# A change to a kernel

A Trainium2 kernel in Tile. Each change is traced through the code before it is run; then its result is given, and at the end why.

## The inputs

From the reference program:

~~~python
kernel_name = 'mk_adj_seq_d2_adj_256_48dfc1'
~~~

The reference program's inputs, by name, type and shape:

~~~text
x: float32 [64, 256, 256]
adj: int32 [64, 256, 256]
L0_gnn_W1: float32 [256, 256]
L0_gnn_a1: float32 [512, 1]
L0_gnn_W2: float32 [256, 256]
L0_gnn_a2: float32 [512, 1]
L0_gnn_w_ff1: float32 [256, 1024]
L0_gnn_b_ff1: float32 [1024]
L0_gnn_w_ff2: float32 [1024, 256]
L0_gnn_b_ff2: float32 [256]
L0_gnn_g_ln1: float32 [256]
L0_gnn_b_ln1: float32 [256]
L0_gnn_g_ln2: float32 [256]
L0_gnn_b_ln2: float32 [256]
L1_gnn_Wq: float32 [256, 256]
L1_gnn_bq: float32 [256]
L1_gnn_Wk: float32 [256, 256]
L1_gnn_bk: float32 [256]
L1_gnn_Wv: float32 [4, 256, 256]
L1_gnn_bv: float32 [4, 256]
L1_gnn_Wo: float32 [256, 256]
L1_gnn_bo: float32 [256]
L1_gnn_W1: float32 [256, 1024]
L1_gnn_b1: float32 [1024]
L1_gnn_W2: float32 [1024, 256]
L1_gnn_b2: float32 [256]
L1_gnn_g1: float32 [256]
L1_gnn_beta1: float32 [256]
L1_gnn_g2: float32 [256]
L1_gnn_beta2: float32 [256]
~~~

## The kernel

This version passes the check below. Parts that the changes do not touch are left out, as marked.

~~~python
import math
from contextlib import ExitStack
import concourse.bass as bass
import concourse.tile as tile
from concourse import mybir
from concourse.masks import make_identity
from concourse._compat import with_exitstack
F32 = mybir.dt.float32
I32 = mybir.dt.int32
AF = mybir.ActivationFunctionType
ALU = mybir.AluOpType
AX = mybir.AxisListType
PSUM = bass.MemoryType.PSUM
P = 128
NEG = -9000000000000000.0
ALPHA = 0.2
# ... lines 17 to 26 left out
):
    nc = tc.nc
    B, N, F = x.shape
    FF = g_wf1.shape[1]
    NR = t_Wv.shape[0]
    H = 8
    DH = F // H
    KB = F // P
    FB = FF // P
    NB = N // P
    G = 2
    T = G * NB
    TN = G * N
    HPB = P // DH
    assert F == 256 and N == 256 and TN == 512 and DH == 32
    const = ctx.enter_context(tc.tile_pool(name="gconst", bufs=1))
    io = ctx.enter_context(tc.tile_pool(name="gio", bufs=2))
    work = ctx.enter_context(tc.tile_pool(name="gwork", bufs=2))
    psum = ctx.enter_context(tc.tile_pool(name="gpsum", bufs=1, space=PSUM))
    ctx.enter_context(nc.allow_non_contiguous_dma(reason="vectors, once"))
    def bank(name):
        return psum.tile([P, 512], F32, tag="g", name=name, bufs=3)
# ... lines 49 to 80 left out
        wt = work.tile([P, KB, F], F32, tag="h1", name=f"{name}wt", bufs=1)
# ... lines 82 to 98 left out
    wf1, wf2 = weight(g_wf1, "wf1"), weight(g_wf2, "wf2")
    bf1 = column(g_bf1, "bf1")
    lg1, lb1 = column(g_g1, "lg1"), column(g_b1, "lb1")
    lg2, lb2 = column(g_g2, "lg2"), column(g_b2, "lb2")
    rg1, rb1, rg2, rb2 = row(g_g1, "rg1"), row(g_b1, "rb1"), row(g_g2, "rg2"), row(g_b2, "rb2")
    rbf2, rbo, rbt2 = row(g_bf2, "rbf2"), row(t_bo, "rbo"), row(t_b2, "rbt2")
    wq, wk, wo = weight(t_Wq, "wq"), weight(t_Wk, "wk"), weight(t_Wo, "wo")
    bq, bk = column(t_bq, "bq"), column(t_bk, "bk")
# ... lines 107 to 111 left out
    b1 = column(t_b1, "b1")
    lg3, lb3 = column(t_g1, "lg3"), column(t_be1, "lb3")
    rg3, rb3, rg4, rb4 = row(t_g1, "rg3"), row(t_be1, "rb3"), row(t_g2, "rg4"), row(t_be2, "rb4")
# ... lines 115 to 117 left out
    def to_features(src, name, scale=None, shift=None):
        dst = work.tile([P, KB, TN], F32, tag="hT", name=name, bufs=3)
        for k in range(KB):
            ps = bank(f"{name}p{k}")
            for t in range(T):
                nc.tensor.transpose(ps[:, t * P:(t + 1) * P], src[:, t, k * P:(k + 1) * P], ident)
            if scale is None:
                nc.vector.tensor_copy(dst[:, k, :], ps)
            else:
                nc.vector.tensor_scalar(dst[:, k, :], ps, scale[:, k:k + 1], shift[:, k:k + 1],
                                        op0=ALU.mult, op1=ALU.add)
        return dst
    def adjacency(u, af):
        aT, off = [], []
# ... lines 132 to 137 left out
            a = work.tile([P, NB * N], F32, tag="aT", name=f"aT{u}_{b}", bufs=4)
# ... lines 139 to 147 left out
        rows = bank(f"rows{name}")
        for k in range(KB):
            nc.tensor.matmul(rows, wa[:, k, :], hT[:, k, :], start=(k == 0), stop=(k == KB - 1))
        wh = work.tile([P, T, F + 1], F32, tag="wh", name=f"wh{name}")
# ... lines 152 to 164 left out
        rz = work.tile([P, T], F32, tag="rz", name=f"rz{name}")
# ... lines 166 to 179 left out
    def add_blocks(u, name, y, res, b, lhs, rhs, n):
        ps = bank(f"{name}{u}_{b}")
        for i in range(NB):
            t = b * NB + i
            for k in range(n):
                nc.tensor.matmul(ps[:, i * F:(i + 1) * F], lhs(t, k), rhs(b, k),
                                 start=(k == 0), stop=(k == n - 1))
        bt = slice(b * NB, (b + 1) * NB)
        nc.vector.tensor_tensor(y[:, bt, :].rearrange("p t f -> p (t f)"), ps,
                                res[:, bt, :].rearrange("p t f -> p (t f)"), ALU.add)
    def normed(u, l, y):
        st = work.tile([P, T, 6], F32, tag="st", name=f"st{u}_{l}")
        mv = work.tile([P, T, 2], F32, tag="mv", name=f"mv{u}_{l}")
        ve = work.tile([P, T], F32, tag="ve", name=f"ve{u}_{l}")
        rs = work.tile([P, T], F32, tag="rs", name=f"rs{u}_{l}")
        for t in range(T):
            nc.vector.bn_stats(st[:, t, :], y[:, t, :])
            nc.vector.bn_aggr(mv[:, t, :], st[:, t, :])
        nc.vector.tensor_scalar(ve, mv[:, :, 1], EPS, None, op0=ALU.add)
        nc.gpsimd.tensor_tensor(rs, ve, mhalf, ALU.pow)
        for t in range(T):
            nc.vector.tensor_scalar(y[:, t, :], y[:, t, :], mv[:, t, 0:1], rs[:, t:t + 1],
                                    op0=ALU.subtract, op1=ALU.mult)
        return y
    def affine(u, l, xn, g, b):
        r = work.tile([P, T, F], F32, tag="res", name=f"res{u}_{l}")
        nc.gpsimd.tensor_mul(r, xn, g[:, None, :].to_broadcast([P, T, F]))
        nc.gpsimd.tensor_add(r, r, b[:, None, :].to_broadcast([P, T, F]))
        return r
    def feed_forward(u, l, hT, wi, bi, func, wo_, res):
        h1 = work.tile([P, FB, TN], F32, tag="h1", name=f"h1{u}_{l}", bufs=1)
# ... lines 211 to 221 left out
    def attention(u, hT, aT):
        qk = []
# ... lines 224 to 232 left out
        q, k_ = qk
# ... lines 234 to 245 left out
        def weighted(b, h):
            m, a = divmod(h, HPB)
            hp = slice(a * DH, (a + 1) * DH)
# ... lines 249 to 258 left out
            for i in range(NB):
                nc.scalar.activation(e[:, i, :], ps[:, i, :], AF.Exp, bias=nm[:, 0, i:i + 1],
                                     scale=isd, accum_out=nm[:, 1, i:i + 1])
# ... lines 262 to 264 left out
        def applied(b, h, e, po):
            m, a = divmod(h, HPB)
            hp = slice(a * DH, (a + 1) * DH)
# ... lines 268 to 295 left out
    with tc.For_i(0, B // G, 1) as at:
        u = "g"
        xs, af = load(at)
        aT, off = adjacency(u, af)
        hT = to_features(xs, f"xT{u}")
        att, whs = gat_weighted(u, 0, hT, gat1, off)
        hT = work.tile([P, KB, TN], F32, tag="hT", name=f"gT{u}", bufs=3)
# ... lines 303 to 318 left out
        hT = to_features(xn, f"h1T{u}", lg1, lb1)
# ... lines 320 to 322 left out
        hT = to_features(xn, f"h2T{u}", lg2, lb2)
# ... lines 324 to 330 left out
        hT = to_features(xn, f"h3T{u}", lg3, lb3)
# ... lines 332 to 344 left out
):
    nc = tc.nc
    B, N, F = x.shape
    FF = g_wf1.shape[1]
    H = 8
    DH = F // H
    KB = F // P
    FB = FF // P
    NB = N // P
    G = 2
    T = G * NB
    TN = G * N
    NG = B // G
    HPB = P // DH
    WX = F + 4
    WH = F + 2
    assert F == 256 and N == 256 and TN == 512 and DH == 32
    const = ctx.enter_context(tc.tile_pool(name="const", bufs=1))
    io = ctx.enter_context(tc.tile_pool(name="io", bufs=2))
    work = ctx.enter_context(tc.tile_pool(name="work", bufs=2))
    psum = ctx.enter_context(tc.tile_pool(name="psum", bufs=1, space=PSUM))
    ctx.enter_context(nc.allow_non_contiguous_dma(reason="vectors, once"))
    def bank(name):
        return psum.tile([P, 512], F32, tag="g", name=name, bufs=6)
    Q = P // 32
    def load_x(u):
        xq = io.tile([P, KB, TN], F32, tag="xq", name=f"xq{u}", bufs=1)
        xu = x[G * u:G * (u + 1)].rearrange("b (n r) (k q c) -> q k r (b n) c", r=32, k=KB, c=32)
        for q in range(Q):
            for k in range(KB):
                nc.sync.dma_start(xq[q * 32:(q + 1) * 32, k, :].rearrange("r (n c) -> r n c", c=32), xu[q, k])
        g[u].update(xq=xq)
    def load_rows(u):
        y = io.tile([P, T, F], F32, tag="y", name=f"y{u}", bufs=4)
        nc.sync.dma_start(y, x[G * u:G * (u + 1)].rearrange("b (c p) f -> p (b c) f", p=P))
        g[u].update(y=y)
    def load_adjacency(u):
        aq = io.tile([P, T, N], I32, tag="aq", name=f"aq{u}", bufs=1)
        au = adj[G * u:G * (u + 1)].rearrange("b (n r) (j q c) -> q b r j n c", r=32, j=NB, c=32)
        for q in range(Q):
            for b in range(G):
                nc.sync.dma_start(
                    aq[q * 32:(q + 1) * 32, b * NB:(b + 1) * NB, :].rearrange("r j (n c) -> r j n c", c=32),
                    au[q, b])
        g[u].update(aq=aq)
    def load_first():
        h1 = work.tile([P, FB, TN], F32, tag="h1", name="first", bufs=1)
# ... lines 392 to 405 left out
    lowg = const.tile([P, T], F32, name="lowg")
# ... lines 407 to 414 left out
    def columns(vs, name, queue, tag):
        ns = [v.shape[0] // P for v in vs]
        rows = work.tile([P, KB, TN], F32, tag=tag, name=f"{name}r", bufs=1)[:, 0, 0:P]
        t = const.tile([P, sum(ns)], F32, name=name)
        at, views = 0, []
# ... lines 420 to 423 left out
        ps = bank(f"{name}p")
# ... lines 425 to 433 left out
    def gat_weights():
        w1s = work.tile([P, KB, F], F32, tag="hT", name="gw1")
        nc.scalar.dma_start(w1s, g_W1.rearrange("(c p) f -> p c f", p=P))
        w2e = work.tile([P, KB, WX], F32, tag="wh", name="gw2e")
# ... lines 438 to 466 left out
    wf1, wf2 = weight(g_wf1, "wf1"), weight(g_wf2, "wf2")
    lg1, lb1, bf1, lg2, lb2, bq, bk, lg3, lb3, b1 = columns(
        (g_g1, g_b1, g_bf1, g_g2, g_b2, t_bq, t_bk, t_g1, t_be1, t_b1), "cols", nc.scalar, "q")
    rg1, rb1, rg2, rb2 = row(g_g1, "rg1"), row(g_b1, "rb1"), row(g_g2, "rg2"), row(g_b2, "rb2")
    wq, wk, wo = weight(t_Wq, "wq"), weight(t_Wk, "wk"), weight(t_Wo, "wo")
# ... lines 472 to 478 left out
    rg3, rb3, rg4, rb4 = row(t_g1, "rg3"), row(t_be1, "rb3"), row(t_g2, "rg4"), row(t_be2, "rb4")
    def seven(w, name):
        h = FF // 2
        a11, a12, a21, a22 = (w[:, k, o * h:(o + 1) * h] for o in range(2) for k in range(2))
        s1, s2, s4 = (const.tile([P, h], F32, name=f"{name}s{n}") for n in (1, 2, 4))
# ... lines 484 to 487 left out
        return a11, a12, a22, s1, s2, a21, s4
    def seven_out(w, name):
        h = F // 2
        b11, b12, b21, b22 = (w[:, k * FB // 2:(k + 1) * FB // 2, o * h:(o + 1) * h]
                              for k in range(2) for o in range(2))
        t1, t2, t4 = (const.tile([P, FB // 2, h], F32, name=f"{name}t{n}") for n in (1, 2, 4))
        nc.gpsimd.tensor_tensor(t1, b12, b11, ALU.subtract)
        nc.gpsimd.tensor_tensor(t2, b22, t1, ALU.subtract)
        nc.gpsimd.tensor_tensor(t4, b21, t2, ALU.subtract)
        nc.gpsimd.tensor_tensor(b12, b22, b12, ALU.subtract)
        return b11, b21, b22, t1, t2, b12, t4
    def shifted(w, blocks, shift, bias, name):
        ps = bank(f"{name}sp{blocks[0]}")
        for f in blocks:
            for k in range(KB):
                nc.tensor.matmul(ps[:, f:f + 1], w[:, k, f * P:(f + 1) * P], shift[:, k:k + 1],
                                 start=(k == 0), stop=(k == KB - 1))
        fs = slice(blocks[0], blocks[-1] + 1)
        nc.vector.tensor_tensor(bias[:, fs], bias[:, fs], ps[:, fs], ALU.add)
# ... lines 507 to 519 stand in the diff
            scaled(w, lg2)
        yield
        ps = bank("rbvp")
        for k in range(KB):
            nc.tensor.matmul(ps, lb2[:, k:k + 1].to_broadcast([P, P]), wv[:, k].rearrange("p r f -> p (r f)"),
                             start=(k == 0), stop=(k == KB - 1))
        nc.vector.tensor_tensor(rbv, rbv, ps, ALU.add)
        scaled(wv.rearrange("p c r f -> p c (r f)"), lg2)
        shifted(w1, range(FB // 2), lb3, b1, "b1")
        yield
        shifted(w1, range(FB // 2, FB), lb3, b1, "b1")
        scaled(w1, lg3)
        w1s.extend(seven(w1, "w1"))
        w2s.extend(seven_out(w2, "w2"))
        yield
    fold = folding()
    rows = work.tile([P, T, 2 * F], F32, tag="v", name="rows", bufs=1)
    for n, (rb, v) in enumerate(((rb1, g_bf2), (rb2, t_bo), (rb3, t_b2))):
        nc.gpsimd.tensor_add(rb, rb, row(v, None, rows[:, n, :F]))
    mark = {}
    def behind(*names):
        stack = ExitStack()
        for n in names:
            stack.enter_context(tc.issue_after(mark[n].ins))
        return stack
    def to_features(src, name):
        dst = work.tile([P, KB, TN], F32, tag="hT", name=name)
        for k in range(KB):
            ps = bank(f"{name}p{k}")
            for t in range(T):
                nc.tensor.transpose(ps[:, t * P:(t + 1) * P], src[:, t, k * P:(k + 1) * P], ident)
            (nc.vector.tensor_copy if k else nc.scalar.copy)(dst[:, k, :], ps)
        return [dst[:, k] for k in range(KB)]
    def adjacency(u, aq):
        aT = work.tile([P, T, N], I32, tag="aT", name=f"aT{u}")
        nc.vector.transpose(aT.rearrange("p t n -> p (t n)"), aq.rearrange("p t n -> p (t n)"))
        return aT
    def normed_features(u, l, xn, natural=False, queues=(nc.sync,)):
        yt = work.tile([P, Q, KB, T, 32], F32, tag="yt", name=f"yt{u}_{l}", bufs=1)
# ... lines 559 to 563 left out
            hT = work.tile([P, KB, TN], F32, tag="hT", name=f"hT{u}_{l}")
# ... lines 565 to 570 left out
        hT = work.tile([P, Q, KB, T, 32], F32, tag="hT", name=f"hT{u}_{l}")
# ... lines 572 to 581 left out
    def early_first(z):
        d = g[z]
        d["aT"] = work.tile([P, T, N], I32, tag="aT", name=f"aT{z}")
        for b in range(G):
# ... lines 586 to 590 left out
            nc.scalar.copy(d["aT"][:, b * NB:(b + 1) * NB, :].rearrange("p t n -> p (t n)"), ps)
        d["xT"] = to_features(d["y"], f"xT{z}")
    def checked(u, aq):
        a = aq.rearrange("p t n -> p (t n)")
        nc.vector.scalar_tensor_tensor(a, a, 1.0, a, op0=ALU.subtract, op1=ALU.mult,
                                       accum_out=other[:, u:u + 1])
    def projected(u, hT, blocks, xp):
        if xp is None:
            xp = work.tile([P, T, WX], F32, tag="wh", name=f"xp{u}")
        for t in blocks:
            ps = bank(f"xpp{u}_{t}")
# ... lines 602 to 604 left out
            nc.scalar.copy(xp[:, t, :], ps[:, :WX])
        return xp
    def score_rows(u, l, wh, c):
        rows = bank(f"rows{u}_{l}")
        for t in range(T):
# ... lines 610 to 637 stand in the diff
        for t in blocks:
            b, i = divmod(t, NB)
            ps = bank(f"hpp{u}_{t}")
            for j in range(NB):
                nc.tensor.matmul(ps[:, :WH], s[:, b * NB + j, i * P:(i + 1) * P],
                                 xp[:, b * NB + j, :WH], start=(j == 0), stop=(j == NB - 1))
            nc.scalar.copy(hp[:, t, :WH], ps[:, :WH])
        return hp
    def add_blocks(u, name, y, b, lhs, rhs, n):
        ps = bank(f"{name}{u}_{b}")
        for i in range(NB):
            t = b * NB + i
            for k in range(n):
                nc.tensor.matmul(ps[:, i * F:(i + 1) * F], lhs(t, k), rhs(b, k),
                                 start=(k == 0), stop=(k == n - 1))
        yb = y[:, b * NB:(b + 1) * NB, :].rearrange("p t f -> p (t f)")
        mark["summed"] = nc.vector.tensor_tensor(yb, ps, yb, ALU.add)
    def normed(u, l, y, blocks=range(T)):
        applied_norm(y, *norm(u, l, y, blocks))
# ... lines 657 to 663 stand in the diff
        for t in blocks:
            nc.vector.bn_stats(st[:, t, :], y[:, t, :])
            nc.vector.bn_aggr(mv[:, t, :], st[:, t, :])
        nc.gpsimd.tensor_scalar(rs[:, bt], mv[:, bt, 1], EPS, 0.0, op0=ALU.add, op1=ALU.add)
        nc.gpsimd.tensor_tensor(rs[:, bt], rs[:, bt], mhalf[:, bt], ALU.pow)
        if l == 3:
            nc.gpsimd.tensor_add(high[:, bt], high[:, bt], mv[:, bt, 0])
        return blocks, mv, rs, nm
    def applied_norm(y, blocks, mv, rs, nm):
        bt = slice(blocks[0], blocks[0] + len(blocks))
        nc.vector.scalar_tensor_tensor(nm[:, bt], mv[:, bt, 0], -1.0, rs[:, bt],
                                       op0=ALU.mult, op1=ALU.mult)
        for t in blocks:
            mark["normed"] = nc.scalar.activation(y[:, t, :], y[:, t, :], AF.Identity,
                                                  bias=nm[:, t:t + 1], scale=rs[:, t:t + 1])
    def affine(y, g_, b_):
        nc.vector.tensor_mul(y, y, g_[:, None, :].to_broadcast(list(y.shape)))
        nc.vector.tensor_add(y, y, b_[:, None, :].to_broadcast(list(y.shape)))
    def hidden_seven(u, l, hT, w, bi, func, h1, tt):
        a11, a12, a22, s1, s2, s3, s4 = w
        quarter = [[hT[k][:, b * NB:(b + 1) * NB] for b in range(G)] for k in range(KB)]
        def moving(n):
            return tt[:, n * N:(n + 1) * N].rearrange("p (t a r) -> p t a r", t=NB, r=32)
        def sub(n, x_, y_):
            nc.vector.tensor_tensor(moving(n), x_, y_, ALU.subtract)
        sub(0, quarter[0][1], quarter[0][0])
        sub(1, quarter[1][1], moving(0))
        sub(2, quarter[1][1], quarter[0][1])
        sub(3, quarter[1][0], moving(1))
        halves = range(2)
        one, two = ([None, None] for _ in halves)
        def out(h, o, b):
            f = o * FB // 2 + 2 * h
            return h1[:, f:f + 2, b * N:(b + 1) * N]
        def product(ps, h, w_, m, first):
            for i in range(2):
                f = 2 * h + i
                nc.tensor.matmul(ps[:, i * N:(i + 1) * N], w_[:, f * P:(f + 1) * P], m,
                                 start=first and i == 0, stop=True,
                                 skip_group_check=True)
        def pair(ps):
            return ps.rearrange("p (f n) -> p f n", f=2)
        def copied(h, o, b, ps):
            mark["copied"] = nc.scalar.copy(out(h, o, b), pair(ps))
        def added(h, o, b):
            mark["added"] = nc.vector.tensor_tensor(out(h, o, b), pair(one[h]), out(h, o, b), ALU.add)
        def done(h, o, b, ps=None):
            for i in range(2):
                f = o * FB // 2 + 2 * h + i
                y = h1[:, f, b * N:(b + 1) * N]
                nc.scalar.activation(y, y if ps is None else ps[:, i * N:(i + 1) * N], func,
                                     bias=bi[:, f:f + 1])
        def step(name):
            n, h = name[0], "ab".index(name[1])
            if n == "2":
                two[h] = bank(f"h1b{u}_{l}_{h}")
                product(two[h], h, a12, quarter[1][0], True)
                copied(h, 0, 0, two[h])
            elif n == "1":
                one[h] = bank(f"h1a{u}_{l}_{h}")
                product(one[h], h, a11, quarter[0][0], True)
                added(h, 0, 0)
            elif n == "5":
                product(two[h], h, s1, moving(0), True)
                copied(h, 1, 1, two[h])
                mark["fifth"] = mark["copied"]
            elif n == "3":
                product(two[h], h, s4, quarter[1][1], False)
                copied(h, 0, 1, two[h])
            elif n == "6":
                product(one[h], h, s2, moving(1), False)
                added(h, 0, 1)
            elif n == "r":
                for f in range(2 * h, 2 * h + 2):
                    nc.scalar.activation(h1[:, f, :], h1[:, f, :], func, bias=bi[:, f:f + 1])
            elif n == "7":
                product(one[h], h, s3, moving(2), False)
                added(h, 1, 1)
            elif n == "s":
                done(h, 1, 1)
            else:
                product(one[h], h, a22, moving(3), False)
                done(h, 1, 0, one[h])
        def steps(names):
# ... lines 748 to 822 stand in the diff
        wvf = wv.rearrange("p c r f -> p c (r f)")
        for t in blocks:
            ps = bank(f"vp{u}_{t}")
            for k in range(KB):
                nc.tensor.matmul(ps, hT[k][:, t * P:(t + 1) * P], wvf[:, k, :],
                                 start=(k == 0), stop=(k == KB - 1))
            nc.vector.tensor_tensor(v[:, t, :], ps, rbv, ALU.add)
        return v
    isd = 1.0 / math.sqrt(DH)
    def weighted(u, b, m, q, k_, aT):
        n = f"{u}_{b}_{m}"
        ps = [bank(f"sp{n}_{a}") for a in range(HPB)]
        for j in range(NB):
            j0 = b * N + j * P
            for a in range(HPB):
                hp = slice(a * DH, (a + 1) * DH)
                nc.tensor.matmul(ps[a][:, j * N:(j + 1) * N], k_[hp, m, j0:j0 + P],
                                 q[hp, m, b * N:(b + 1) * N], start=True, stop=True)
        e = work.tile([P, HPB, NB * N], F32, tag="e", name=f"e{n}")
        ea = work.tile([P, HPB, NB * N], F32, tag="ea", name=f"ea{n}")
# ... lines 843 to 845 left out
        return b, m, ab, e, ea
    def masked(b, m, ab, e, ea, pairs=(0, 2)):
        for a in pairs:
            nc.vector.tensor_tensor(ea[:, a:a + 2, :], e[:, a:a + 2, :],
                                    ab[:, None, :].to_broadcast([P, 2, NB * N]), ALU.mult)
    def node_sums(b, m, ab, e, ea):
        es = work.tile([P, HPB, N], F32, tag="es", name=f"es_{b}_{m}")
        mark[f"summed{b * KB + m}"] = nc.vector.tensor_add(es, e[:, :, 0:N], e[:, :, N:2 * N])
        return e, ea, es
    def applied(b, m, v, e, ea, es, po, zo):
        terms = [(j, v[:, b * NB + j, r * F + m * P:r * F + (m + 1) * P], w)
                 for r, w in ((0, e), (1, ea)) for j in range(NB)]
        for n, (j, vs, w) in enumerate(terms):
            for a in range(HPB):
                hp = slice(a * DH, (a + 1) * DH)
                nc.tensor.matmul(po[hp, m * N:(m + 1) * N], vs[:, hp], w[:, a, j * N:(j + 1) * N],
                                 start=(n == 0), stop=(n == len(terms) - 1))
        for a in range(HPB):
# ... lines 864 to 870 stand in the diff
        nc.gpsimd.tensor_add(low, low, rq)
        nc.vector.transpose(rz.rearrange("p (n r) -> p n r", r=32),
                            rq[:, :, None].to_broadcast([P, KB * N // 32, 32]))
        mark[f"divided{b}"] = nc.vector.tensor_tensor(
            oT[:, :, b * N:(b + 1) * N], po.rearrange("p (m n) -> p m n", m=KB),
            rz.rearrange("p (m n) -> p m n", m=KB), ALU.mult)
    def early(z):
        d = g[z]
        xT = work.tile([P, KB, TN], F32, tag="hT", name=f"xT{z}")
        nc.vector.transpose(xT.rearrange("p k n -> p (k n)"), d["xq"].rearrange("p k n -> p (k n)"))
        d["xT"] = [xT[:, k] for k in range(KB)]
    def early_adjacency(z):
        g[z]["aT"] = adjacency(z, g[z]["aq"])
# ... lines 884 to 931 stand in the diff
        affine(y[:, bt, :], rg4, rb4)
        b = slice(G * u + bt.start // NB, G * u + bt.stop // NB)
        nc.sync.dma_start(out[b].rearrange("b (c p) f -> p (b c) f", p=P), y[:, bt, :])
    def finish(u, y, b):
        normed(u, 3, y, range(b * NB, (b + 1) * NB))
        stored(u, y, slice(b * NB, (b + 1) * NB))
    def first_hidden(x_):
        X = g[x_]
        hT = X["hT"]
        if x_ == 0:
            hT = [h.rearrange("p (t a r) -> p t a r", t=T, r=32) for h in hT]
        X["h1"] = work.tile([P, FB, TN], F32, tag="h1", name=f"h1{x_}_0", bufs=1)
        tt = work.tile([P, Q, KB, T, 32], F32, tag="yt", name=f"tt{x_}_0", bufs=1)
        return hidden_seven(x_, 0, hT, wf1s, bf1, AF.Relu, X["h1"],
                            tt.rearrange("p q k t r -> p (q k t r)"))
    def piece():
        if left:
# ... lines 949 to 957 stand in the diff
        def scores(n):
            e[n] = weighted(y_, *quads[n], q, k_, Y["aT"])
        def masks(n, *pairs):
            masked(*e[n], *pairs)
        def totals(n):
            e[n] = node_sums(*e[n])
        def sums(n):
            b, m = quads[n]
            if m == 0:
                acc[b] = [psum.tile([P, 512], F32, tag=t_, name=f"{t_}{y_}_{b}") for t_ in ("po", "zo")]
# ... lines 968 to 974 stand in the diff
        def first(names, ends=0):
            if X:
                steps(names)
# ... lines 978 to 988 stand in the diff
            steps = first_hidden(x_) if X else None
            scores(1)
            if Z:
                early(z)
            masks(1)
            totals(1)
            piece()
            sums(0)
            first("2a 1a 5a", 1)
            scores(2)
            sums(1)
            shares(0)
            first("3a 6a", 1)
            masks(2, (0,))
            first("2b 1b")
            masks(2, (2,))
            first("5b 7a 3b ra 6b")
            totals(2)
            first("4a 7b")
            scores(3)
# ... lines 1009 to 1109 stand in the diff
        affine(g[0]["y"], rg1, rb1)
        load_x(2)
# ... lines 1112 to 1120 stand in the diff
        for u in range(NG):
            turn(u, u + 1, u + 2)
    c = work.tile([P, 4], F32, tag="mv", name="checks")
    for n, v in enumerate((low, lowg, high, other)):
        nc.vector.tensor_reduce(c[:, n:n + 1], v, AX.X, ALU.add)
    s = work.tile([P, 1], F32, tag="ve", name="checked")
    nc.vector.tensor_reduce(s, c[:, 0:3], AX.X, ALU.add)
# ... lines 1128 to 1130 left out
    nc.vector.tensor_tensor(good[:, 0:1], good[:, 0:1], good[:, 1:2], ALU.mult)
    ps = bank("goodp")
    nc.tensor.matmul(ps[:1, :1], good[:, 0:1], ones[:, 0:1], start=True, stop=True)
    nc.vector.tensor_scalar(bad, ps[:1, :1], -1.0, float(P), op0=ALU.mult, op1=ALU.add)
# ... lines 1135 to 1150 left out
def kernel(**inputs):
# ... lines 1152 to 1156 left out
    for name in _INS:
        a = _np.ascontiguousarray(inputs[name])
        arrays[f"in_{name}_dram"] = a
        args.append(nc.dram_tensor(f"in_{name}_dram", a.shape, mybir.dt.from_np(a.dtype), kind="ExternalInput").ap())
    shape = inputs["x"].shape
    args.append(nc.dram_tensor("out_0_dram", shape, F32, kind="ExternalOutput").ap())
# ... lines 1163 to 1166 left out
~~~

## The check

Each version is built for the chip and then run in the instruction-level simulator with its race detector on. The run must end, and the outputs must be finite and agree with the reference within bounds. A version can fail by a data race, a semaphore race, a deadlock, NaN or inf, wrong values, a read of memory that it has not written, or a refusal by the build. The simulator fills memory that was never written with NaN and refuses most reads of bytes that still belong to an earlier tile. Tile gives a tile its slot at its first write; tiles of one tag take their slots in the order in which the code first writes them, while other ready work may be reordered; a deadlock over slots is found when the kernel is built. The race detector takes semaphore waits and drains, with what follows from them, as order. Queue order serves between TensorE's matmuls and transposes, except in the row-tile case below; on another engine it does not order a compute instruction's write after an earlier compute instruction's read, whatever the distance. It also counts as data races, when nothing orders them, two engines on one PSUM bank and 32-partition quadrant, reads included; two matmuls from different row tiles of one tiling mode into one bank and quadrant; and two Pool instructions in which different Q7 cores both read or both write the same 16 partitions, the cores being counted from each operand's start partition. A wait on an engine's compute instruction covers its earlier compute instructions. Most reads of SBUF or PSUM bytes last written under another tensor's name are refused, padding included.

## Change 1, to the kernel above

~~~diff
--- before.py
+++ after.py
@@ -507,13 +507,14 @@
     def scaled(w, scale):
         for k in range(KB):
             nc.gpsimd.tensor_scalar(w[:, k], w[:, k], scale[:, k:k + 1], 1.0, op0=ALU.mult, op1=ALU.mult)
-    wf1s, w1s, w2s = [], [], []
+    wf1s, wf2s, w1s, w2s = [], [], [], []
     def folding():
         shifted(wf1, range(FB // 2), lb1, bf1, "bf1")
         yield
         shifted(wf1, range(FB // 2, FB), lb1, bf1, "bf1")
         scaled(wf1, lg1)
         wf1s.extend(seven(wf1, "wf1"))
+        wf2s.extend(seven_out(wf2, "wf2"))
         yield
         for w, bias, name in ((wq, bq, "bq"), (wk, bk, "bk")):
             shifted(w, range(KB), lb2, bias, name)
@@ -610,28 +611,37 @@
             nc.tensor.transpose(rows[:, t * P:(t + 1) * P],
                                 wh[:, t, c:c + 1].to_broadcast([P, P]), ident)
         return rows
-    def gat_softmax(u, l, wh, rows, c, aT):
-        name = f"{u}_{l}"
-        s = (work.tile([P, T, N], F32, tag="s", name=f"s{name}", bufs=1) if u > 1 else
-             work.tile([P, 2 * T, N], F32, tag="e", name=f"s{name}")[:, :T])
-        z = work.tile([P, T], F32, tag="z", name=f"z{name}")
-        for b in range(G):
+    class Softmax:
+        def __init__(s, u, l, wh, rows, c):
+            s.u, s.wh, s.rows, s.c = u, wh, rows, c
+            s.s = (work.tile([P, T, N], F32, tag="s", name=f"s{u}_{l}", bufs=1) if u > 1 else
+                   work.tile([P, 2 * T, N], F32, tag="e", name=f"s{u}_{l}")[:, :T])
+            s.z = work.tile([P, T], F32, tag="z", name=f"z{u}_{l}")
+        def block(s, b):
+            return s.s[:, b * NB:(b + 1) * NB, :].rearrange("p t n -> p (t n)")
+        def scores(s, b):
             for t in range(b * NB, (b + 1) * NB):
-                nc.scalar.activation(s[:, t, :], rows[:, b * N:(b + 1) * N], AF.Identity,
-                                     bias=wh[:, t, c:c + 1])
-            sb = s[:, b * NB:(b + 1) * NB, :].rearrange("p t n -> p (t n)")
-            nc.vector.scalar_tensor_tensor(sb, sb, ALPHA, sb, op0=ALU.mult, op1=ALU.max)
-            nc.scalar.activation(sb, sb, AF.Exp)
+                nc.scalar.activation(s.s[:, t, :], s.rows[:, b * N:(b + 1) * N], AF.Identity,
+                                     bias=s.wh[:, t, s.c:s.c + 1])
+            nc.vector.scalar_tensor_tensor(s.block(b), s.block(b), ALPHA, s.block(b), op0=ALU.mult, op1=ALU.max)
+        def exp(s, b):
+            nc.scalar.activation(s.block(b), s.block(b), AF.Exp)
+        def masks(s, b):
             for t in range(b * NB, (b + 1) * NB):
-                nc.vector.scalar_tensor_tensor(s[:, t, :], s[:, t, :], 1.0, aT[:, t, :],
-                                               op0=ALU.mult, op1=ALU.mult,
-                                               accum_out=z[:, t:t + 1])
-        nc.vector.reciprocal(z, z)
-        nc.gpsimd.tensor_add(lowg, lowg, z)
-        return s, z
-    def scaled_rows(wh, z, w):
-        for t in range(T):
-            mark["scaled"] = nc.scalar.activation(wh[:, t, :w], wh[:, t, :w], AF.Copy, scale=z[:, t:t + 1])
+                nc.vector.scalar_tensor_tensor(s.s[:, t, :], s.s[:, t, :], 1.0, g[s.u]["aT"][:, t, :],
+                                               op0=ALU.mult, op1=ALU.mult, accum_out=s.z[:, t:t + 1])
+        def shares(s):
+            nc.vector.reciprocal(s.z, s.z)
+            nc.gpsimd.tensor_add(lowg, lowg, s.z)
+        def all(s):
+            for b in range(G):
+                s.scores(b)
+                s.exp(b)
+                s.masks(b)
+            s.shares()
+        def scaled(s, w):
+            for t in range(T):
+                nc.scalar.activation(s.wh[:, t, :w], s.wh[:, t, :w], AF.Copy, scale=s.z[:, t:t + 1])
     def gat_first(u, s, xp, hp=None, blocks=range(T)):
         if hp is None:
             hp = work.tile([P, T, WX], F32, tag="wh", name=f"hp{u}")
@@ -657,7 +667,7 @@
     def norm(u, l, y, blocks=range(T)):
         n, t0 = f"{u}_{l}_{blocks[0]}", blocks[0]
         bt = slice(t0, t0 + len(blocks))
-        st = work.tile([P, T, 6], F32, tag="st", name=f"st{n}")
+        st = work.tile([P, T, 6], F32, tag="st", name=f"st{n}", bufs=1)
         mv = work.tile([P, T, 2], F32, tag="mv", name=f"mv{n}")
         rs = work.tile([P, T], F32, tag="rs", name=f"rs{n}")
         nm = work.tile([P, T], F32, tag="nm", name=f"nm{n}")
@@ -748,75 +758,55 @@
             for name in names.split():
                 step(name)
         return steps
-    def hidden_out_block(u, l, y, h1, wo_, t):
-        b, i = divmod(t, NB)
-        if i == 0:
-            hidden_ps[u, l] = bank(f"yfp{l}_{u}_{b}")
-        ps = hidden_ps[u, l]
-        for k in range(FB):
-            nc.tensor.matmul(ps[:, i * F:(i + 1) * F], h1[:, k, t * P:(t + 1) * P], wo_[:, k, :],
-                             start=(k == 0), stop=(k == FB - 1))
-        if i == NB - 1:
-            yb = y[:, b * NB:(b + 1) * NB, :].rearrange("p t f -> p (t f)")
-            nc.vector.tensor_tensor(yb, ps, yb, ALU.add)
-    def hidden_out_seven(u, l, y, h1, w, s1, s2, s3, s4):
-        b11, b21, b22, t1, t2, t3, t4 = w
-        K2, F2 = FB // 2, F // 2
-        a11, a12, a21, a22 = (h1[:, k * K2:(k + 1) * K2, b * N:(b + 1) * N]
-                              for b in range(2) for k in range(2))
-        nc.vector.tensor_tensor(s1, a21, a22, ALU.add)
-        nc.vector.tensor_tensor(s2, s1, a11, ALU.subtract)
-        nc.vector.tensor_tensor(s4, a12, s2, ALU.subtract)
-        mark["quarters"] = nc.vector.tensor_tensor(s3, a11, a21, ALU.subtract)
-        def product(ps, a, w_, first):
+    class HiddenOut:
+        def __init__(s, u, l, y, h1, w, sums):
+            K2 = FB // 2
+            s.n, s.y, s.w, s.s = f"{l}_{u}", y, w, sums
+            s.a = [h1[:, k * K2:(k + 1) * K2, b * N:(b + 1) * N] for b in range(2) for k in range(2)]
+            s.ps = {}
+        def sums(s, *which):
+            a11, a12, a21, a22 = s.a
+            s1, s2, s3, s4 = s.s
+            for n in which:
+                o, x_, y_, op = ((s1, a21, a22, ALU.add), (s2, s1, a11, ALU.subtract),
+                                 (s3, a11, a21, ALU.subtract), (s4, a12, s2, ALU.subtract))[n - 1]
+                mark["quarters"] = nc.vector.tensor_tensor(o, x_, y_, op)
+        def product(s, n):
+            b11, b21, b22, t1, t2, t3, t4 = s.w
+            K2, F2 = FB // 2, F // 2
+            if n in (1, 2, 5):
+                s.ps[n] = bank(f"yf{n}_{s.n}")
+            for old, new in ((1, 6), (6, 7), (7, 4), (5, 3)):
+                if n == new:
+                    s.ps[n] = s.ps[old]
+            a, w_ = {1: (s.a[0], b11), 2: (s.a[1], b21), 5: (s.s[0], t1), 6: (s.s[1], t2),
+                     3: (s.s[3], b22), 7: (s.s[2], t3), 4: (s.a[3], t4)}[n]
             for i in range(NB):
                 for k in range(K2):
-                    nc.tensor.matmul(ps[:, i * F2:(i + 1) * F2], a[:, k, i * P:(i + 1) * P], w_[:, k, :],
-                                     start=first and i == 0 and k == 0, stop=True, skip_group_check=True)
-        def added(b, o, ps):
-            yq = y[:, b * NB:(b + 1) * NB, o * F2:(o + 1) * F2]
-            nc.vector.tensor_tensor(yq, ps[:, :F].rearrange("p (i f) -> p i f", i=NB), yq, ALU.add)
-        n = f"{l}_{u}"
-        one = bank(f"yf1{n}")
-        product(one, a11, b11, True)
-        added(0, 0, one)
-        yield
-        two = bank(f"yf3{n}")
-        product(two, s1, t1, True)
-        added(1, 1, two)
-        yield
-        ps = bank(f"yf2{n}")
-        product(ps, a12, b21, True)
-        added(0, 0, ps)
-        yield
-        product(one, s2, t2, False)
-        added(0, 1, one)
-        yield
-        product(two, s4, b22, False)
-        added(0, 1, two)
-        yield
-        product(one, s3, t3, False)
-        added(1, 1, one)
-        yield
-        product(one, a22, t4, False)
-        added(1, 0, one)
-        yield
-    hidden_ps = {}
-    def hidden_out(u, l, y, h1, wo_):
-        for t in range(T):
-            hidden_out_block(u, l, y, h1, wo_, t)
-    def queries_keys(u, hT):
-        qk = []
-        for w, c, name in ((wq, bq, "q"), (wk, bk, "k")):
-            d = work.tile([P, KB, TN], F32, tag=name, name=f"{name}{u}", bufs=1)
-            for m in range(KB):
-                ps = bank(f"{name}p{u}_{m}")
-                for k in range(KB):
-                    nc.tensor.matmul(ps, w[:, k, m * P:(m + 1) * P], hT[k],
-                                     start=(k == 0), stop=(k == KB - 1))
-                nc.scalar.activation(d[:, m, :], ps, AF.Identity, bias=c[:, m:m + 1])
-            qk.append(d)
-        return qk
+                    nc.tensor.matmul(s.ps[n][:, i * F2:(i + 1) * F2], a[:, k, i * P:(i + 1) * P], w_[:, k, :],
+                                     start=n in (1, 2, 5) and i == 0 and k == 0, stop=True,
+                                     skip_group_check=True)
+        def add(s, n):
+            b, o = {1: (0, 0), 2: (0, 0), 5: (1, 1), 6: (0, 1), 3: (0, 1), 7: (1, 1), 4: (1, 0)}[n]
+            F2 = F // 2
+            yq = s.y[:, b * NB:(b + 1) * NB, o * F2:(o + 1) * F2]
+            nc.vector.tensor_tensor(yq, s.ps[n][:, :F].rearrange("p (i f) -> p i f", i=NB), yq, ALU.add)
+        def __call__(s, *which):
+            for n in which:
+                s.product(n)
+                s.add(n)
+    def out_sums(u, l):
+        return [work.tile([P, HPB, NB * N], F32, tag=t, name=f"{t}q{u}_{l}")[:, :, i * N:(i + 1) * N]
+                for t in ("e", "ea") for i in range(2)]
+    def projection(u, hT, name, w, c):
+        d = work.tile([P, KB, TN], F32, tag=name, name=f"{name}{u}", bufs=1)
+        def step(m):
+            ps = bank(f"{name}p{u}_{m}")
+            for k in range(KB):
+                nc.tensor.matmul(ps, w[:, k, m * P:(m + 1) * P], hT[k],
+                                 start=(k == 0), stop=(k == KB - 1))
+            nc.scalar.activation(d[:, m, :], ps, AF.Identity, bias=c[:, m:m + 1])
+        return d, step
     def values(u, hT, blocks, v=None):
         if v is None:
             v = work.tile([P, T, 2 * F], F32, tag="v", name=f"v{u}", bufs=1)
@@ -864,7 +854,7 @@
             nc.tensor.matmul(zo[a * DH:(a + 1) * DH, m * N:(m + 1) * N], ones, es[:, a, :],
                              start=True, stop=True)
     def divided(u, b, po, zo, oT):
-        rz = work.tile([P, KB * N], F32, tag="rz", name=f"rz{u}_{b}", bufs=1)
+        rz = work.tile([P, KB * N], F32, tag="s" if u < NG - 1 else "yt", name=f"rz{u}_{b}", bufs=1)
         rq = work.tile([P, KB * N // 32], F32, tag="rq", name=f"rq{u}_{b}")
         nc.vector.transpose(rz, zo)
         nc.vector.reciprocal(rq, rz.rearrange("p (n r) -> p n r", r=32)[:, :, 0])
@@ -884,48 +874,42 @@
     def project(z, blocks=range(T)):
         d = g[z]
         d["xp"] = projected(z, d["xT"], blocks, d.get("xp"))
-    def first_rows(z):
-        g[z]["rows"] = score_rows(z, 0, g[z]["xp"], F + 2)
+    def first_scores(z):
+        d = g[z]
+        d["m"] = Softmax(z, 0, d["xp"], score_rows(z, 0, d["xp"], F + 2), F + 3)
+    def second_scores(z):
+        d = g[z]
+        d["m"] = Softmax(z, 1, d["hp"], score_rows(z, 1, d["hp"], F), F + 1)
     def first_softmax(z):
+        first_scores(z)
+        g[z]["m"].all()
+        g[z]["m"].scaled(WH)
+    def second_softmax(z):
+        second_scores(z)
+        g[z]["m"].all()
+        g[z]["m"].scaled(F)
+    def first_sums(z, blocks=range(T)):
         d = g[z]
-        d["s"], d["z"] = gat_softmax(z, 0, d["xp"], d["rows"], F + 3, d["aT"])
-    def first_scaled(z):
-        scaled_rows(g[z]["xp"], g[z]["z"], WH)
-    def first_scores(z):
-        first_rows(z)
-        first_softmax(z)
-        first_scaled(z)
-    def second_rows(z):
-        g[z]["rows"] = score_rows(z, 1, g[z]["hp"], F)
-    def second_softmax(z):
+        d["hp"] = gat_first(z, d["m"].s, d["xp"], None if blocks[0] == 0 else d["hp"], blocks)
+    def second_sums(z):
         d = g[z]
-        d["s"], d["z"] = gat_softmax(z, 1, d["hp"], d["rows"], F + 1, d["aT"])
-        scaled_rows(d["hp"], d["z"], F)
-    def second_scores(z):
-        second_rows(z)
-        second_softmax(z)
-    def second_sums(x_, on_tensor=False):
-        d = g[x_]
-        s, hp, y = d["s"], d["hp"], d["y"]
         for b in range(G):
-            add_blocks(x_, "ygp", y, b,
-                       lambda t, k: s[:, t // NB * NB + k, t % NB * P:(t % NB + 1) * P],
-                       lambda b, k: hp[:, b * NB + k, :F], NB)
-        normed(x_, 0, y)
-        if on_tensor:
-            next(fold)
-        d["hT"] = to_features(y, f"h1T{x_}") if on_tensor else normed_features(x_, 0, y)
+            add_blocks(z, "ygp", d["y"], b,
+                       lambda t, k: d["m"].s[:, t // NB * NB + k, t % NB * P:(t % NB + 1) * P],
+                       lambda b, k: d["hp"][:, b * NB + k, :F], NB)
     left = []
-    def out_pieces(u, y, h1, last):
+    def out_pieces(u, y, h1):
         if u == NG - 2:
             s = [work.tile([P, T, N], F32, tag="s", name=f"sq{u}", bufs=1),
                  work.tile([P, T, WX], F32, tag="wh", name=f"wq{u}")[:, :, :N]]
             s += [io.tile([P, T, N], F32, tag=t, name=f"sq{u}_{t}", bufs=1) for t in ("xq", "aq")]
         else:
-            s = [work.tile([P, HPB, NB * N], F32, tag=t, name=f"{t}q{u}")[:, :, i * N:(i + 1) * N]
-                 for t in ("e", "ea") for i in range(2)]
-        for n, _ in enumerate(hidden_out_seven(u, 1, y, h1, w2s, *s)):
-            if last and n in (4, 6):
+            s = out_sums(u, 1)
+        end = HiddenOut(u, 1, y, h1, w2s, s)
+        end.sums(1, 2, 4, 3)
+        for n, p in enumerate((1, 5, 2, 6, 3, 7, 4)):
+            end(p)
+            if n in (4, 6):
                 finish(u, y, n // 6)
             yield
     def stored(u, y, bt):
@@ -949,9 +933,10 @@
             next(left[0], None)
     def turn(y_, x_, z):
         Y, X, Z = (g.get(u) for u in (y_, x_, z))
-        hT = Y["hT"]
-        q, k_ = queries_keys(y_, hT)
+        hT, y = Y["hT"], Y["y"]
         quads = [(b, m) for b in range(G) for m in range(KB)]
+        q, query = projection(y_, hT, "q", wq, bq)
+        k_, key = projection(y_, hT, "k", wk, bk)
         oT = q
         acc = [None] * G
         e = {}
@@ -968,7 +953,6 @@
             applied(b, m, v, *e.pop(n), *acc[b])
         def shares(b):
             divided(y_, b, *acc[b], oT)
-        y = Y["y"]
         def out_(b):
             add_blocks(y_, "yop", y, b, lambda t, k: oT[:, k, t * P:(t + 1) * P],
                        lambda b, k: wo[:, k, :], KB)
@@ -978,11 +962,21 @@
             else:
                 for _ in range(ends):
                     piece()
-        scores(0)
-        if z + 1 < NG:
-            load_x(z + 1)
-        with tc.manual_schedule(engines={getattr(mybir.EngineType, n) for n in
-                                         ("PE", "SP", "DVE", "Activation")[:4 if X else 2]}):
+        order = tc.manual_schedule(engines={getattr(mybir.EngineType, n) for n in
+                                            ("PE", "SP", "DVE", "Activation")[:4 if X else 2]})
+        with order:
+            query(0)
+            query(1)
+            if X:
+                applied_norm(X["y"], *X.pop("n"))
+            key(0)
+            key(1)
+            if X:
+                X["hT"] = normed_features(x_, 0, X["y"])
+                affine(X["y"], rg1, rb1)
+            scores(0)
+            if z + 1 < NG:
+                load_x(z + 1)
             masks(0)
             totals(0)
             v = values(y_, hT, range(T))
@@ -1009,101 +1003,146 @@
             first("sa rb sb", 2)
             masks(3)
             totals(3)
-            sums(2)
-            last = norm(waiting[0][0], 3, waiting[0][1]) if waiting else None
             if Z:
                 project(z, range(0, T // 2))
             first("4b")
+            sums(2)
             sums(3)
+            last = norm(waiting[0][0], 3, waiting[0][1]) if waiting else None
             shares(1)
             out_(0)
             piece()
             if Z:
                 project(z, range(T // 2, T))
+            if X:
+                out = HiddenOut(x_, 0, X["y"], X["h1"], wf2s, out_sums(x_, 0))
+                out.sums(1, 2)
             out_(1)
             if Z:
-                first_rows(z)
+                first_scores(z)
             if waiting:
                 applied_norm(waiting[0][1], *last)
-            normed(y_, 2, y)
+            n = norm(y_, 2, y)
+            if X:
+                out.product(1)
+                out.sums(4, 3)
+            applied_norm(y, *n)
             if Z:
                 early_adjacency(z)
-        if X:
-            hT = normed_features(y_, 2, y, queues=(nc.sync, nc.scalar))
-        if Z:
-            with behind("transposed", "placed"):
-                first_softmax(z)
-        if X:
-            affine(X["y"], rg1, rb1)
-        else:
-            piece()
-            hT = to_features(y, f"h3T{y_}")
-            hT = [h.rearrange("p (t a r) -> p t a r", t=T, r=32) for h in hT]
-        affine(y, rg3, rb3)
-        if X:
-            hidden_out(x_, 0, X["y"], X["h1"], wf2)
-        h1 = work.tile([P, FB, TN], F32, tag="h1", name=f"h1{y_}_1", bufs=1)
-        tt = work.tile([P, HPB, NB * N], F32, tag="e", name=f"tt{y_}_1")
-        second = hidden_seven(y_, 1, hT, w1s, b1, AF.Gelu, h1, tt.rearrange("p a n -> p (a n)"))
-        second("2a 1a 2b 1b 5a 5b")
-        if Z:
-            with behind("copied"):
-                first_scaled(z)
-        second("3a 3b 6a ra 6b rb")
-        if Z:
-            Z["hp"] = gat_first(z, Z["s"], Z["xp"], None, range(0, T // 2))
-        second("7a sa 7b sb")
-        if Z:
-            gat_first(z, Z["s"], Z["xp"], Z["hp"], range(T // 2, T))
-        second("4a 4b")
-        if X:
-            with behind("fifth"):
-                normed(x_, 1, X["y"])
-            X["hT"] = (normed_features(x_, 1, X["y"], natural=True) if Z
-                       else to_features(X["y"], f"h2T{x_}"))
-        if Z:
+            if X:
+                out.product(2)
+                hT = normed_features(y_, 2, y, queues=(nc.sync, nc.scalar))
+                out.add(1)
+                out.add(2)
+            else:
+                piece()
+                hT = to_features(y, f"h3T{y_}")
+                hT = [h.rearrange("p (t a r) -> p t a r", t=T, r=32) for h in hT]
+                affine(y, rg3, rb3)
+            if X:
+                out(5)
+            if Z:
+                Z["m"].scores(0)
+            if X:
+                out(6)
+            if Z:
+                Z["m"].scores(1)
+                Z["m"].exp(0)
+                Z["m"].exp(1)
+            if X:
+                out(3)
+            h1 = work.tile([P, FB, TN], F32, tag="h1", name=f"h1{y_}_1", bufs=1)
+            tt = work.tile([P, HPB, NB * N], F32, tag="e", name=f"tt{y_}_1")
+            second = hidden_seven(y_, 1, hT, w1s, b1, AF.Gelu, h1, tt.rearrange("p a n -> p (a n)"))
+            if X:
+                out(7)
+            if Z:
+                Z["m"].masks(0)
+            if X:
+                out(4)
+            second("2a 1a")
+            if Z:
+                Z["m"].masks(1)
+                Z["m"].shares()
+            second("2b 1b")
+            if X:
+                n = norm(x_, 1, X["y"])
+            second("5a 5b")
+            if Z:
+                Z["m"].scaled(WH)
+            if z + 1 < NG:
+                load_adjacency(z + 1)
+            second("3a 3b 6a 6b")
+            if waiting:
+                stored(*waiting.pop(), slice(0, T))
+            if z + 1 < NG:
+                load_rows(z + 1)
+            if X:
+                applied_norm(X["y"], *n)
+            if Z:
+                first_sums(z, range(0, T // 2))
+            second("ra rb 7a 7b")
+            if Z:
+                X["hT"] = normed_features(x_, 1, X["y"], natural=True)
+                first_sums(z, range(T // 2, T))
+            if X:
+                affine(y, rg3, rb3)
+            second("sa sb 4a 4b")
+            if X and not Z:
+                X["hT"] = to_features(X["y"], f"h2T{x_}")
+            if y_ >= NG - 2:
+                pieces = out_pieces(y_, y, h1)
+                if X:
+                    left.append(pieces)
+                    affine(X["y"], rg2, rb2)
+                else:
+                    for _ in pieces:
+                        pass
+                return
+            second_scores(z)
+            out = HiddenOut(y_, 1, y, h1, w2s, out_sums(y_, 1))
+            out.product(1)
+            out.sums(1, 2)
+            Z["m"].scores(0)
+            out.add(1)
+            out.product(2)
+            Z["m"].scores(1)
+            Z["m"].exp(0)
+            Z["m"].exp(1)
+            out.sums(4, 3)
+            out.add(2)
+            out(5)
+            Z["m"].masks(0)
+            out(6)
+            Z["m"].masks(1)
+            Z["m"].shares()
+            Z["m"].scaled(F)
+            out(3)
+            affine(X["y"], rg2, rb2)
+            out(7)
             checked(z, Z["aq"])
-        if z + 1 < NG:
-            load_adjacency(z + 1)
-        if waiting:
-            with behind("added"):
-                stored(*waiting.pop(), slice(0, T))
-        if z + 1 < NG:
-            load_rows(z + 1)
-        if Z:
-            second_rows(z)
-        pieces = out_pieces(y_, y, h1, y_ >= NG - 2)
-        if y_ == NG - 2:
-            left.append(pieces)
-            affine(X["y"], rg2, rb2)
-            return
-        for n, _ in enumerate(pieces):
-            if Z and n == 2:
-                second_softmax(z)
-            if Z and n == 5:
-                second_sums(z)
-        if not X:
-            return
-        with behind("summed", "quarters"):
-            affine(X["y"], rg2, rb2)
-        waiting.append((y_, y))
+            second_sums(z)
+            Z["n"] = norm(z, 0, Z["y"])
+            out(4)
+            waiting.append((y_, y))
     waiting = []
-    def first_sums(z):
-        g[z]["hp"] = gat_first(z, g[z]["s"], g[z]["xp"])
     with tc.manual_schedule(engines={mybir.EngineType.PE, mybir.EngineType.SP}):
-        for stage in (early_first, project, first_scores):
+        for stage in (early_first, project, first_softmax):
             stage(0)
         early_first(1)
         next(fold)
-        for stage in (project, first_scores):
+        for stage in (project, first_softmax):
             stage(1)
         first_sums(0)
         next(fold)
-        second_scores(0)
+        second_softmax(0)
         first_sums(1)
         next(fold)
-        second_scores(1)
-        second_sums(0, on_tensor=True)
+        second_softmax(1)
+        second_sums(0)
+        normed(0, 0, g[0]["y"])
+        next(fold)
+        g[0]["hT"] = to_features(g[0]["y"], "h1T0")
         with behind("summed"):
             for u in range(2):
                 checked(u, g[u]["aq"])
@@ -1112,9 +1151,12 @@
         load_rows(2)
         load_adjacency(2)
         first_hidden(0)("2a 1a 2b 1b 5a 5b 3a 3b 6a ra 6b rb 7a sa 7b sb 4a 4b")
-        hidden_out(0, 0, g[0]["y"], g[0]["h1"], wf2)
+        first = HiddenOut(0, 0, g[0]["y"], g[0]["h1"], wf2s, out_sums(0, 0))
+        first.sums(1, 2, 4, 3)
+        first(1, 2, 5, 6, 3, 7, 4)
         normed(0, 1, g[0]["y"])
         second_sums(1)
+        g[1]["n"] = norm(1, 0, g[1]["y"])
         g[0]["hT"] = to_features(g[0]["y"], "h2T0")
         affine(g[0]["y"], rg2, rb2)
         next(fold)
~~~

### Trace

**Step 1. The hunks.**
- `folding`: adds `wf2s.extend(seven_out(wf2, "wf2"))`, three new const tiles, `wf2` quadrant b12 overwritten on GpSimd.
- `Softmax` replaces `gat_softmax` and `scaled_rows`; tags s, e, z; reads `aT` late.
- `norm`: `st` gets `bufs=1`.
- `HiddenOut` replaces both hidden-out forms; `out_sums` takes tags e, ea; `projection` splits q/k.
- `divided`: `rz` moves to tag s, or yt for the last group.
- Stage helpers regrouped; `second_sums` loses its norm and transpose.
- `out_pieces`: always finishes.
- `turn`: q/k projections interleaved; the whole body enters `manual_schedule` (PE, SP, DVE, Activation; PE and SP only without X).
- Tail of `turn` reordered; prologue adapted, `g[1]["n"]` added.

**Step 2. Space.** `wf1s` unpacks `h = FF // 2`, and `hidden_seven` uses blocks 2h+i up to 3, so FB = 8. Each `seven_out` tile is [P,4,128] fp32, 2 KiB; three add 6 KiB. Tag rz ([P,512], 2 KiB) is gone; `st` saves 96 B. Net growth is about 3.9 KiB. The total cannot be formed, since the allocations in lines 82-98, 392-414 and 438-478 are left out. Tags s (4 KiB) and yt (4 KiB) hold the 2 KiB `rz`. Every use of both has `bufs=1`.

**Step 3. `wf2` in place.** `hidden_out(..., wf2)` was the only raw reader in this function; both calls are removed. `wf2s` fills at the second `next(fold)`, before `first = HiddenOut(0, 0, ...)` unpacks `s.w` in `product`. Closed.

**Step 4. Arithmetic.** The tables match the old generator: 1 = a11·b11 → (0,0); 5 = s1·t1 → (1,1); 2 = a12·b21 → (0,0); 6 on bank 1 → (0,1); 3 on bank 5 with s4·b22 → (0,1); 7 → (1,1); 4 → (1,0). Every call site runs `add(1)` before product 6, `add(5)` before 3, then 6, 7, 4 in order. `sums` runs 1, 2 before 4. In the tail, `out.product(1)` before `out.sums(1, 2)` needs only `s.a[0]`. Sound.

**Step 5. Residual order.** For X, `applied_norm`, `normed_features`, then `affine(rg1)` all precede `out.add(1)`. For y, `normed_features(y_, 2)` precedes `affine(y, rg3, rb3)`, which precedes the layer-1 `out.add(1)`. `X["hT"]` at layer 1 is taken before `affine(rg2)`. `Z["n"]` comes after `second_sums(z)`. Group 0 is stored in turn 1; groups NG-2 and NG-1 go through `finish`.

**Step 6. Tags mv, rs, nm (2 slots).** Prologue: n(0,0), n(0,1), then n(1,0). n(1,0) is applied at the head of turn 0, with no norm between. In turn u: `last`, n(y,2), n(x,1), n(z,0). `last` is applied before `norm(y_, 2)`; n(y,2) is applied before n(x,1); n(x,1) before n(z,0). At most two are live. With `bufs=1`, `st` is read only by `bn_aggr` in the same call on DVE.

**Step 7. Tag h1 (1 slot).** Can the new `h1` be written before the layer-0 `out` has finished reading `X["h1"]`? Its first write is `copied` in `second("2a 1a")`, after `out(4)`, the last reader (a22) in PE order. `hidden_seven` itself only writes `tt`. In the other direction, the layer-1 `out(4)` ends the turn before the next `first("2a 1a 5a")`.

**Step 8. Tags e, ea (2 slots).** Scores 2 and 3 are freed at `sums(2)`, `sums(3)`. `out.sums(1, 2)` then writes `eq`. `out.sums(4, 3)` writes `eaq`. `tt` takes the other e slot, last read by `sums(3)` or `sums(2)`. The layer-1 `eq` needs the layer-0 `eq` slot, freed at `out(6)`, earlier. Next turn: `scores(0)` takes `tt`'s slot, freed at "4b". `scores(1)` takes `eq`, freed at `out(6)`. In the prologue, `eq0_0` follows s1_1 in the other slot (s0_1, freed by `second_sums(0)`), so `second_sums(1)` later still owns s1_1.

**Step 9. Tag s (1 slot), now with `rz`.** Writes in turn u: rz(0), rz(1), s(z,0) at `scores(0)`, s(z,1), next rz. s(z,0) is last read by `first_sums(z, 2..3)`, before the second `scores(0)`. s(z,1) is last read by `second_sums(z)`. In turn NG-2: rz, rz, then `sq`, whose first write sits in the generator, first run by `piece()` in turn NG-1. There `rz` uses yt, so `sq` does not block it. Without X, no `tt` or `normed_features` uses yt in that turn.

**Step 10. Tag hT (2 slots).** Entering turn u≥1, Y.hT is live. X.hT(0) takes the slot of h3, freed at "3b". `early(z)` writes xT in Y.hT's slot, after `values`. h3 takes X.hT(0)'s slot, freed at `first("5b 7a 3b ra 6b")`. X.hT(1) takes xT's slot, freed by `project(z, 2..3)`. In turn 0, the other slot holds h1T0, freed by `first_hidden(0)`. Tag yt alternates yt(x,0), tt(x,0), yt(y,2), yt(x,1), each freed before the next. The body of `normed_features` is partly left out.

**Step 11. Tag g, head of turn.** PSUM holds 6 g banks plus po and zo. A tile waits for a free slot of its tag. q0, q1, k0, k1 are freed by ACT at once; four score banks are freed by the exps. In the middle, `first("4b")` now precedes `sums(2)`, which frees one[b] earlier.

**Step 12. Tag g, layer-0 out.** Held banks: rows (until `scores(1)`), yf1 (until `add(4)`), yf2, yf5. That is 4. At "2a 1a", `out(7)` and `out(4)` are done, and yf5 was freed at `add(3)`. Then two[a], one[a], two[b], one[b] make 4. After "3a 3b" the two banks free. `first_sums` takes transient banks beside one[a], one[b]: at most 2 held plus transients. In the tail, rows, yf1, yf2, yf5 make 4; `second_sums` runs with only yf1 held. The free-pool count never exceeds 6.

**Step 13. Tags wh, aT, y, aq.** wh: xp(z) and hp(z) share two slots; hp(z) is freed at `second_sums(z)` in the same turn. aT(z) is written by `early_adjacency(z)` after `masks(3)` frees aT(y). y (4 slots): `load_rows(z+1)` follows `stored`, as before.

**Step 14. Tag aq (1 slot).** Who reads aq(z)? `early_adjacency(z)` and `checked(z, Z["aq"])`. The old code ran `checked` directly before `load_adjacency(z + 1)`. The new code has `load_adjacency(z + 1)` after `Z["m"].scaled(WH)`, and `checked(z, ...)` near the end of the turn, after `out(7)`. The load into aq(z+1) needs the single slot, released only after `checked(z)` on DVE.

**Step 15. The cycle.** SP is in the manual set. After the aq loads, SP carries the store DMA in `stored`, `load_rows(z + 1)` and the DMAs of `normed_features(x_, 1, ..., natural=True)` with `queues=(nc.sync,)`. On DVE, before `checked(z)`, stands `affine(X["y"], rg2, rb2)`, which writes X.y after `normed_features` reads it. Whether the DMA reads X.y or yt lies in lines 559-581, left out. If DVE transposes X.y into yt before the DMAs, that edge is DVE only. Any post-DMA DVE or ACT step placing hT would sit ahead of `checked` in manual order and close the cycle; the marks "transposed" and "placed" name two stages, but the engine of "placed" is not printed. If it is the DMA, hT is first needed in the next turn and no cycle forms here. The store and y(z+1) are also not needed before `checked`.

**Step 16. Other readers behind the blocked SP.** yt(x,1) is released by those DMAs, and is next needed in turn u+1, after `checked(z)`. PE in the tail needs rows, h1, s, hp, the sums and the `w2s` weights. `out[b]` stores are terminal. The printed lines show a delay, not a cycle. `Z["aq"]` still names aq(z), since the load updates `g[z+1]`.

**Step 17. Weighing.** No certain fault appears. The riskiest access is `load_adjacency(z + 1)` waiting on `checked(z, Z["aq"])`; it is closed because `checked` reads only `aq` and nothing printed ahead of it on DVE consumes a later SP transfer. The 3.9 KiB growth is the second risk. The forecast is a pass.

Verdict before the run: it passes the check (chance of passing: 57 in 100).

### Result

The version deadlocked.

~~~text
DeadlockException: Deadlock detected!
Tile eq0_0_622 (needed by I-626, InstTensorTensor from kernel.py::773) is waiting for a slot of tag 'e' of pool 'work' (bufs=2); all of that tag's slots are held by eq0_0_621, s1_1_455.
If the tiles on a line above must be live at the same time, raise bufs= for their tag or give some of them another tag.
  line 1205, in kernel: with tile.TileContext(nc) as tc:
~~~

## Trying a fix

The waiting tile `eq0_0_622` is the second tag e tile of one `out_sums(0, 0)` call. In `out_sums`, `work.tile` stands inside `for i in range(2)`, so each tag gets two full tiles and half of each is used. The prologue runs `second_softmax(1)`, whose `Softmax` puts `s1_1_455` in tag e. Then `first.sums(1, 2, 4, 3)` writes s1 into `eq0_0_621` and s2, I-626, into `eq0_0_622`. With `bufs=2` no slot is left. `s1_1` is read last by `second_sums(1)`, behind product 6 in the manual PE order, and product 6 needs s2. The added prologue call set this off; step 8 counted one e tile. One repair is to let both sums share a slot. Doing so in `out_sums` also serves every turn and adds no buffer.

~~~diff
--- before.py
+++ after.py
@@ -797,6 +797,6 @@
                 s.add(n)
     def out_sums(u, l):
-        return [work.tile([P, HPB, NB * N], F32, tag=t, name=f"{t}q{u}_{l}")[:, :, i * N:(i + 1) * N]
-                for t in ("e", "ea") for i in range(2)]
+        pair = [work.tile([P, HPB, NB * N], F32, tag=t, name=f"{t}q{u}_{l}") for t in ("e", "ea")]
+        return [w[:, :, i * N:(i + 1) * N] for w in pair for i in range(2)]
     def projection(u, hT, name, w, c):
         d = work.tile([P, KB, TN], F32, tag=name, name=f"{name}{u}", bufs=1)
~~~

`s1` and `s2` become disjoint halves of one e tile, `s3` and `s4` of one ea tile. The prologue then needs two e slots: `s1_1` and `eq0_0`. No sum is written after its tile's first product, so sharing adds no cycle, and the tile size is unchanged. The remaining risk is a later fault that this early stop hid: `load_adjacency(z + 1)` holding SP until `checked(z)`, or the bank order of the rewritten turn. Passing seems somewhat likelier than not. Chance of passing: 66 in 100.

The patched version passed the check.

The run confirms the miscount of tiles and shows that none of the later risks named in the forecast fails the check; the patched version was not run on a chip. The patch cures the fault for the check and keeps the whole change. It gives up separate release: the slot of `s1` is now held until product 6 has read `s2`. No other printed place needs the same mend, since `out_pieces` takes its e and ea tiles from `out_sums`.

## Why change 1 failed

The deciding rule is in the message: a tile waits for a free slot of its tag, and tag e has two. Neither held slot could come free, since the sum that waits also reads s1 from the first e tile of the pair, while `s1_1` waits for matmuls queued behind a product of that same sum.

Before the change the prologue used `hidden_out`, which took no e tile. Only `out_pieces` took such pairs, after `second("4a 4b")` had finished with `tt`, and groups above 1 keep their scores in tag s.

On a chip. The build stops while the instructions are being ordered, so no program exists and nothing reaches a chip.

The trace in hindsight. Step 8 went wrong: "`eq0_0` follows s1_1 in the other slot (s0_1, freed by `second_sums(0)`), so `second_sums(1)` later still owns s1_1." The slot it names is right, but it is one slot, and the step itself noted that s1_1 stays live; 1 + 2 = 3 tiles against 2 slots would have given the deadlock.

The same miscount makes "`tt` takes the other e slot" false for the failing version. In a turn with X both slots go to `eq` tiles, and `tt` gets one only after `out(5)`. "The layer-1 `eq` needs the layer-0 `eq` slot, freed at `out(6)`" is short by a tile too: the second layer-1 `eq` tile also needs the slot of `tt`, freed at "4b". It also makes "`scores(0)` takes `tt`'s slot" false there for the turns before NG-2: the two layer-1 `eq` tiles take both slots, so `scores(0)` of the next turn takes the slot freed at the layer-1 `out(5)`.

Step 17 ranked the aq load as the main risk. The message does not concern it, and the patched version passed with that load left in its place.

To carry over. When a helper that allocates tiles is called from a new place, count how many tiles of each tag one call makes, loops and comprehensions included. Add the tiles of that tag still live there and compare with `bufs`. If the sum is larger, check whether the last uses of the held tiles can run without the waiting write; in a manually ordered queue they cannot when they stand behind an instruction that needs it.
